# A change to a kernel

A Trainium2 kernel in raw Bass. Each change is traced through the code before it is run; then its result is given, and at the end why.

## The inputs

From the reference program:

~~~python
kernel_name = 'mk_lm_tower_d1_tok_ids256_r4_ffdf00'
~~~

The reference program's inputs, by name, type and shape:

~~~text
x: int32 [2, 2048]
mask_BS_i0_1: int32 [2, 2048]
itok_BS_0_299: int32 [2, 2048]
L0_tok_skill_w: float32 [21]
L0_tok_skill_b: float32 [21]
L0_tok_att_w: float32 [21]
L0_tok_att_b: float32 [21]
L0_tok_mast_w: float32 [22]
L0_tok_mast_b: float32 [22]
L0_tok_proj_w: float32 [64, 64]
L0_tok_proj_b: float32 [64]
L0_attn_W_in: float32 [256, 64]
L0_attn_conv_w: float32 [128, 128]
L0_attn_conv_b: float32 [128]
L0_attn_x_proj_w: float32 [2, 48, 128]
L0_attn_dt_w: float32 [2, 128, 16]
L0_attn_dt_b: float32 [2, 128]
L0_attn_A_logs: float32 [256, 16]
L0_attn_Ds: float32 [256]
L0_attn_ln_w: float32 [128]
L0_attn_ln_b: float32 [128]
L0_attn_W_out: float32 [64, 128]
L0_ffn_route_id: int32 [64]
L0_ffn_Wi: float32 [128, 64]
L0_ffn_bi: float32 [128]
L0_ffn_Wr: float32 [2, 16, 128, 128]
L0_ffn_br: float32 [2, 16, 128]
L0_ffn_Ws: float32 [2, 1, 128, 128]
L0_ffn_bs: float32 [2, 1, 128]
L0_ffn_Wo: float32 [64, 128]
L0_ffn_bo: float32 [64]
~~~

## The kernel

This version passes the check below. Parts that the changes do not touch are left out, as marked.

~~~python
from contextlib import ExitStack
import concourse.bass as bass
from concourse import mybir
F32 = mybir.dt.float32
BF16 = mybir.dt.bfloat16
I32 = mybir.dt.int32
U16 = mybir.dt.uint16
ALU = mybir.AluOpType
ACT = mybir.ActivationFunctionType
AX = mybir.AxisListType
ds = bass.ds
B, L = 2, 2048
NSK = 75
E = 64
DI = 128
K = 2
N = 16
# ... lines 18 to 23 left out
T = B * L
NC = T // 128
CB = L // 128
HC = 512
CQ = L // HC
NSEG = B * K * CQ
TB = HC // 128
PG = 32
NP = N // 2
NA = 2
# ... lines 34 to 39 stand in the diff
EPS = 1e-5
XMAX = 39.0
Q = T // HC
GQ = HC // TG
CF = {}
_at = 0
for _n, _w in (("iota", NSK), ("ident", 128), ("tri", 128), ("cen128", 128), ("one128", 128), ("one64", 128),
               ("m36", 2), ("mbr", 2), ("eid", 2), ("indf", CB * CB), ("id32", PG)):
    CF[_n] = (_at, _at + _w)
    _at += _w
CFW = _at
CBF = {"tri": (0, 128), "ind": (128, 128 + CB * CB), "ident": (128 + CB * CB, 256 + CB * CB)}
CBW = 256 + CB * CB
CHN = ["conv_b", "dt_b0", "dt_b1", "d0", "d1", "ln_w", "ln_b", "bi", "bo"]
def segment(s):
# ... lines 55 to 61 stand in the diff
        def sb(name, shape, dt=F32):
            return ctx.enter_context(nc.sbuf_tensor(name, shape, dt))
        def sem(name):
            return ctx.enter_context(nc.semaphore(name))
        ps = ctx.enter_context(nc.psum_tensor("ps", [128, 8, 512], F32))
        cf = sb("cf", [128, CFW])
        cbf = sb("cbf", [128, CBW], BF16)
# ... lines 69 to 71 left out
        pmean = sb("pmean", [DI, 4])
        win = sb("win", [E, 2 * DI])
        cvt = sb("cvt", [DI, DI])
        xb = sb("xb", [DI, K, N])
        xc = sb("xc", [DI, K * N])
        wdt = sb("wdt", [DI, K, DI])
        al = sb("al", [DI, K * N])
        na = sb("na", [DI, K * N])
        wou = sb("wou", [DI, 128])
# ... lines 81 to 90 left out
        dsum = sb("dsum", [DI, 1])
        eps = sb("eps", [128, 1])
        ysv = sb("ysv", [DI, CQ - 1, HC])
# ... lines 94 to 105 left out
        gx = sb("gx", [DI, FR])
        GC = 3 * 128
        g36 = sb("g36", [FR, GC], BF16)
        f36 = sb("f36", [FR, T], BF16)
        u = sb("u", [DI, T])
        z = sb("z", [DI, T])
        wall = z[:].rearrange("p (x l j) -> p x l j", x=NX, l=NL)
        dcen = sb("dcen", [DI, DI])
        dl = sb("dl", [DI, 3, HC])
# ... lines 115 to 128 stand in the diff
        f36n = big[0:FR, 8400:10448].bitcast(BF16)
        parts = big[:, 10448:11600].bitcast(BF16).rearrange("p (v c i j f) -> p v c i j f", v=2, c=NC, i=3, j=3)
        outer = big[:, 11600:12112].rearrange("p (f c) -> p f c", c=NC)
        outg = big[:, 12112:12624].rearrange("p (f c) -> p f c", c=NC)
        cm = big[0:CB, 12624:13648].bitcast(BF16)
        cmf = big[0:CB, 13648:15696]
        gwr = big[0:FR, 15696:15696 + GC]
        gwh = big[0:FR, 15696 + GC:15696 + 2 * GC].bitcast(BF16).rearrange("p (r c) -> p r c", r=2)
        xd = big[0:R, 16512:16768].rearrange("p (k d) -> p k d", k=K)
        dw = big[0:R, 16768:17024].rearrange("p (k d) -> p k d", k=K)
        br = big[0:BR, 17024:17280]
        brr = big[0:BR, 17280:17536]
        rest = big[:, 17536:17792].rearrange("p (v f) -> p v f", v=2)
        sq, rs, tt, hn, fa, fb = (hb[:, 0, 3 + 2 * w:5 + 2 * w, :] for w in range(6))
        fc = hb[:, 0, 0:2, :]
# ... lines 144 to 161 left out
        part_step, fts_ready, fts_copied = (sem(n) for n in ("part_step", "parts_t", "parts_t_copied"))
        xz_ready, xz_done = sem("xz_ready"), sem("xz_done")
        x_ready, x_min, x_exp, x_ln, x_delta, x_du = (sem(n) for n in (
            "dt_ready", "dt_clamped", "dt_exp", "dt_ln", "delta", "du"))
        dut_ready, dut_copied, bt_ready, d_built = (sem(n) for n in (
            "du_t", "du_t_copied", "b_t", "b_diag"))
        c_ready, c_copied, carried = sem("c_rows"), sem("c_rows_copied"), sem("carried")
        c_stored = [sem(f"c_stored{q}") for q in range(Q)]
        c_loaded = [sem(f"c_spread{r}") for r in range(NCR)]
        b_ready, b_copied, b_copied_v, a_ready, scan_done = (sem(n) for n in (
            "b_ready", "b_copied", "b_copied_vector", "a_ready", "scan_done"))
        p_done, sum_done, y_taken = (sem(n) for n in (
            "p_done", "sum_done", "y_taken"))
# ... lines 175 to 179 left out
        we_loaded = [[sem(f"experts_loaded{p}{half}") for half in range(2)] for p in range(2)]
        out_stored = sem("out_stored")
        W2, WDT = slice(0, FR), slice(FR, FR + K * DI)
        GX, GRAM = slice(WDT.stop, WDT.stop + FR), slice(WDT.stop + FR, WDT.stop + FR + NF * NF)
        def con(name, rows=128):
            a, b_ = CF[name]
            return cf[0:rows, a:b_]
        def chn(name, rows=128):
            i = CHN.index(name)
            return ch[0:rows, i:i + 1]
        def cb_view(ap):
            return ap.rearrange("p (b c) -> p c b", b=B)
        def taken(s):
            r = s % (2 * CQ)
# ... lines 194 to 201 stand in the diff
        def last(s):
            return HC - 1 if segment(s)[1] == 0 else 0
        def cbn(name, rows=128):
            a, b_ = CBF[name]
            return cbf[0:rows, a:b_]
        def opt_ge(eng, s, v, ok):
            if ok:
                eng.wait_ge(s, v)
        def experts(eng, q, p, half):
            for i in range(GQ // 2):
                g = half * (GQ // 2) + i
                e = eng.value_load(slot[0:1, ds(q * GQ + g, 1)], min_val=0, max_val=NX)
# ... lines 214 to 224 stand in the diff
            sp.dma_start(tk[:], tok).then_inc(s_tok, 16)
            sp.dma_start(cf[:, 0:NSK], consts[:, 0:NSK]).then_inc(s_iota, 16)
            sp.dma_start(cbf[:], constb.bitcast(BF16)).then_inc(s_cb, 16)
            sp.dma_start(cm[:], cmask.bitcast(BF16)).then_inc(s_cm, 16)
            sp.dma_start(cf[:, NSK:CFW], consts[:, NSK:CFW]).then_inc(s_con, 16)
            sp.dma_start(si[:], ws).then_inc(s_si, 16)
            for dst, src in ((al, alog), (wou, wout), (wi_, wit), (wo_, wo), (br, brb), (rtb, routeb), (rt, route)):
                sp.dma_start(dst[:], src).then_inc(s_late, 16)
            sp.dma_start(wall, wr.rearrange("x i l j -> i x l j")).then_inc(s_wall, 16)
            sp.wait_ge(si_ready, 1)
            sp.wait_ge(wall_summed, 1)
            sp.dma_start(wsum[0:NX].rearrange("x i l j -> i x l j"), wall).then_inc(wsum_stored, 16)
            sp.dma_start(wsum[NX], si[:]).then_inc(wsum_stored, 16)
            sp.wait_ge(route_step, 5)
            sp.wait_ge(wsum_stored, 32)
            for q in range(2):
                experts(sp, q, q, 0)
            for s in range(NSEG):
# ... lines 243 to 249 stand in the diff
                    opt_ge(sp, p_done, (blk - NCR + 1) * (CN // 2), blk >= NCR)
                    src = crow[q, k * N + i * CN:k * N + (i + 1) * CN, :].rearrange("n t -> (n t)")
                    sp.dma_start(cr[:, blk % NCR].rearrange("p n t -> p (n t)"), src.partition_broadcast(128)
                                 ).then_inc(c_loaded[blk % NCR], 16)
            with sp.Fori(0, Q // 2 - 1) as qq:
                for p in range(2):
                    sp.wait_ge(q_l1, 2 * qq + p + 1)
                    experts(sp, 2 * qq + p + 2, p, 0)
                for p in range(2):
                    sp.wait_ge(q_out, 2 * qq + p + 1)
                    sp.dma_start(out[:, ds((2 * qq + p) * HC, HC)], z[0:E, ds((2 * qq + p) * HC, HC)]
                                 ).then_inc(out_stored, 16)
            for q in (Q - 2, Q - 1):
                sp.wait_ge(q_out, q + 1)
                sp.dma_start(out[:, q * HC:(q + 1) * HC], z[0:E, q * HC:(q + 1) * HC]).then_inc(out_stored, 16)
            sp.wait_ge(out_stored, 16 * Q)
        @block.gpsimd
        def _(pool):
# ... lines 268 to 272 left out
            pool.tensor_tensor(wall, wall, si[:].unsqueeze(1).to_broadcast([HID, NX, NL, HID]), ALU.add
# ... lines 274 to 277 left out
                experts(pool, q, q, 1)
            def gained(s):
                pool.wait_ge(x_delta, s + 1)
                opt_ge(pool, dut_ready, s - 1, s > 1)
                pool.tensor_tensor(du[:, s % 2, :], dl[:, s % 3, :], u[:, tokens(s)], ALU.mult).then_inc(x_du, 1)
            def pair(s, j):
                at = s * NP + j
# ... lines 285 to 299 stand in the diff
                    pool.wait_ge(q_l1, 2 * qq + p + 1)
                    experts(pool, 2 * qq + p + 2, p, 1)
        @block.scalar
        def _(act):
            for dst, src in ((tm, tokm), (pt, projt), (win, wint), (cvt, convt), (xb, xbt), (xc, xct), (xd, xdt),
                             (dw, dtw), (ch, chan)):
                act.dma_start(dst[:], src).then_inc(s_w, 16)
            act.wait_ge(tot_ready, 1)
            act.activation(tot[:], ps[0:CB, 0, 0:B * NSK], ACT.Copy).then_inc(tot_sb, 1)
            act.preload_act_table_set("natural_log_exp_and_others")
            act.wait_ge(tot_ready, 2)
            act.activation(totr[:], ps[0:CB, 0, 256:256 + B * NSK], ACT.Copy).then_inc(tot_sb, 1)
            act.wait_ge(set1, 1)
            act.activation(w2[:], ps[0:E, 7, W2], ACT.Copy).then_inc(set1_sb, 1)
            act.activation(wdt[:], ps[:, 7, WDT].rearrange("p (k d) -> p k d", k=K), ACT.Copy).then_inc(set1_sb, 1)
            act.wait_ge(set2, 1)
            act.activation(gx[:], ps[:, 7, GX], ACT.Copy).then_inc(set2_sb, 1)
            act.activation(gram[:], ps[:, 7, GRAM], ACT.Copy).then_inc(gram_sb, 1)
            act.wait_ge(s_late, 16 * 7)
            act.activation(na[:], al[:], ACT.Exp).then_inc(exp_a, 1)
            act.wait_ge(exp_a, 1)
            act.activation(na[:], na[:], ACT.Copy, scale=-1.0).then_inc(neg_a, 1)
            act.wait_ge(ss_ready, 4)
            act.activation(ss[:, 2, :], ss[:, 1, :], ACT.Ln).then_inc(rstd_ready, 1)
            act.wait_ge(rstd_ready, 1)
            act.activation(ss[:, 0, :], ss[:, 2, :], ACT.Exp, scale=-0.5).then_inc(rstd_ready, 1)
            act.preload_act_table_set("silu_and_others")
            for w, (dst, bias) in enumerate(((u, chn("conv_b")), (z, 0.0))):
                if w == 1:
                    act.wait_ge(wsum_stored, 32)
                for i in range(Q):
                    act.wait_ge(xz_ready, w * Q + i + 1)
                    act.activation(dst[:, i * HC:(i + 1) * HC], ps[:, 4 + i % 4, :], ACT.Silu, bias=bias
                                   ).then_inc(xz_done, 1)
# ... lines 334 to 357 stand in the diff
                opt_ge(act, x_delta, s + 1, n == 0)
                opt_ge(act, scan_done, st - NA + 1, st >= NA)
                opt_ge(act, fts_copied, 8, n == 0 and s == 0)
                act.activation(ps[:, AB + st % NA, :], dl[:, s % 3, :], ACT.Exp, scale=na[:, k * N + n:k * N + n + 1]
                               ).then_inc(a_ready, 1)
            def take_y(s):
                _, k, q = segment(s)
                act.wait_ge(sum_done, N * (s + 1))
                act.activation(ysv[:, q % CQ, :] if k == 0 else u[:, tokens(s)], ps[:, YB, :], ACT.Copy
                               ).then_inc(y_taken, 1)
            def square(q):
                act.activation(sq[:, q % 2, :], u[:, q * HC:(q + 1) * HC], ACT.Square).then_inc(q_sq, 1)
            def early(n):
                for q in range(2):
# ... lines 372 to 378 stand in the diff
                        act.wait_ge(q_var, q + 1)
                        act.activation(rs[:, q, :], ps[:, early_var[q], :], ACT.Ln, bias=eps[:, 0:1]).then_inc(q_ln, 1)
                    elif step == 3:
                        act.wait_ge(q_ln, q + 1)
                        act.activation(rs[:, q, :], rs[:, q, :], ACT.Exp, scale=-0.5).then_inc(q_rs, 1)
                    elif step == 7:
                        act.wait_ge(q_o, q + 1)
                        act.activation(sq[E:128, q, :], ps[E:128, early_h1[q], :], ACT.Square).then_inc(q_sq2, 1)
                        act.activation(z[0:E, q * HC:(q + 1) * HC], ps[0:E, early_h1[q], :], ACT.Copy)
                    elif step == 9:
                        act.wait_ge(q_var2, q + 1)
                        act.activation(rs[E:128, q, :], ps[E:128, early_var[q], :], ACT.Ln, bias=eps[E:128, 0:1]
                                       ).then_inc(q_ln2, 1)
                    elif step == 10:
                        act.wait_ge(q_ln2, q + 1)
                        act.activation(rs[E:128, q, :], rs[E:128, q, :], ACT.Exp, scale=-0.5).then_inc(q_rs2, 1)
                    elif step == 13:
# ... lines 396 to 432 stand in the diff
            early(N)
            for q in (2, 3):
                square(q)
            take_y(NSEG - 1)
            def rstd(qq):
                for p in range(2):
                    act.wait_ge(q_var, 2 * qq + p + 1)
                    act.activation(rs[:, p, :], ps[:, bank_var[p], :], ACT.Ln, bias=eps[:, 0:1]).then_inc(q_ln, 1)
                for p in range(2):
                    act.wait_ge(q_ln, 2 * qq + p + 1)
                    act.activation(rs[:, p, :], rs[:, p, :], ACT.Exp, scale=-0.5).then_inc(q_rs, 1)
            def save_h1(qq):
# ... lines 445 to 447 left out
                for p in range(2):
                    act.activation(z[0:E, ds((2 * qq + p) * HC, HC)], ps[0:E, bank_h1[p], :], ACT.Copy)
            def rstd2(qq):
                for p in range(2):
                    act.wait_ge(q_var2, 2 * qq + p + 1)
                    act.activation(rs[E:128, p, :], ps[E:128, bank_var[p], :], ACT.Ln, bias=eps[E:128, 0:1]
                                   ).then_inc(q_ln2, 1)
                for p in range(2):
                    act.wait_ge(q_ln2, 2 * qq + p + 1)
                    act.activation(rs[E:128, p, :], rs[E:128, p, :], ACT.Exp, scale=-0.5).then_inc(q_rs2, 1)
            def relu_in(qq):
                for p in range(2):
                    act.wait_ge(q_w, 2 * qq + p + 1)
                    act.activation(fa[:, p, :], ps[:, bank_in[p], :], ACT.Relu, bias=chn("bi")).then_inc(q_f0, 1)
# ... lines 462 to 467 left out
            act.wait_ge(y_taken, taken(NSEG - 1))
            for qq in range(Q // 2 - 1):
# ... lines 470 to 476 left out
                if qq + 2 < Q // 2:
# ... lines 478 to 480 left out
            for p in range(2):
                relu0(Q - 2 + p, p)
            for p in range(2):
                relu1(Q - 2 + p, p)
        @block.vector
        def _(dve):
# ... lines 487 to 491 left out
            iot = con("iota").unsqueeze(1).unsqueeze(1).to_broadcast([128, CB, B, NSK])
# ... lines 493 to 507 left out
            dve.tensor_reduce(pmean[0:E + 1, 0:1], pt[:, 0:E], AX.X, ALU.add).then_inc(proj_c, 1)
# ... lines 509 to 511 left out
            dve.tensor_scalar(pt[:, E:2 * E], pt[:, 0:E], pmean[0:E + 1, 1:2], None, ALU.add).then_inc(proj_c, 1)
            dve.wait_ge(cum_used, 6)
            dve.tensor_reduce(cb_view(ft[:, 1, :]), prod[:, 0], AX.X, ALU.add).then_inc(feat, 1)
# ... lines 515 to 531 left out
            dve.tensor_tensor(si[:], si[:], con("ident").unsqueeze(1).to_broadcast([HID, NL, HID]), ALU.add
# ... lines 533 to 535 left out
            dve.tensor_reduce(cb_view(val[:, 2, :])[:, 0:9], prod[:, 1, 0:9], AX.X, ALU.add).then_inc(feat, 1)
# ... lines 537 to 540 left out
            dve.scalar_tensor_tensor(gwr[:], gwh[:, 0, :], con("m36", FR)[:, 0:1], gp, ALU.mult, ALU.add
# ... lines 542 to 546 left out
            dve.scalar_tensor_tensor(g36[:], gwh[:, 1, :], con("m36", FR)[:, 1:2], gwr[:], ALU.mult, ALU.add
# ... lines 548 to 550 left out
            dve.tensor_reduce(cb_view(val[:, 2, :])[:, 9:CB], prod[:, 1, 9:CB], AX.X, ALU.add).then_inc(feat, 1)
# ... lines 552 to 562 left out
            dve.tensor_reduce(ss[:, 0, :], outg[:].rearrange("p f c -> p c f"), AX.X, ALU.add).then_inc(ss_ready, 1)
            dve.wait_ge(ss_ready, 3)
            dve.tensor_scalar(ss[:, 1, :], ss[:, 0, :], 0.0, EPS, ALU.max, ALU.add).then_inc(ss_ready, 1)
# ... lines 566 to 584 left out
            for c0 in range(4):
                dve.wait_ge(fts_ready, c0 + 1)
                dve.tensor_copy(f36n[:, c0 * 1024:(c0 + 1) * 1024], ps[0:FR, c0, :].bitcast(BF16)
                                ).then_inc(fts_copied, 1)
            dve.wait_ge(s_late, 16 * 7)
            dve.tensor_tensor(dsum[:], chn("d0"), chn("d1"), ALU.add).then_inc(dsum_ready, 1)
            dve.wait_ge(dsum_ready, 1)
            dve.tensor_scalar(dcen[:], con("cen128"), dsum[:, 0:1], None, ALU.mult).then_inc(dcen_ready, 1)
            dve.tensor_reduce(pmean[:, 2:3], wou[:, 0:E], AX.X, ALU.add).then_inc(wou_step, 1)
# ... lines 594 to 596 left out
            dve.tensor_scalar(wou[:, E:2 * E], wou[:, 0:E], pmean[:, 3:4], None, ALU.add).then_inc(wou_step, 1)
            dve.tensor_copy(brh[:], br[:]).then_inc(bias_step, 1)
            dve.wait_ge(bias_step, 1)
            dve.scalar_tensor_tensor(brr[:], brh[:], con("mbr", BR)[:, 0:1], br[:], ALU.mult, ALU.add
# ... lines 601 to 604 left out
            dve.scalar_tensor_tensor(brp[:], brh[:], con("mbr", BR)[:, 1:2], brr[:], ALU.mult, ALU.add
                                     ).then_inc(bias_step, 1)
            dve.tensor_scalar(ohr[:], rtb[:], con("eid", BR)[:, 0:1], con("eid", BR)[:, 1:2], ALU.is_equal, ALU.max
# ... lines 608 to 615 left out
            dve.scalar_tensor_tensor(rtw[:, 3, :], rtw[:, 0, :], -float(NX), rtw[:, 2, :], ALU.add, ALU.mult
                                     ).then_inc(route_step, 1)
            dve.wait_ge(route_step, 4)
            dve.tensor_scalar(slot[:], rtw[:, 3, :], float(NX), None, ALU.add).then_inc(route_step, 1)
            for c0 in range(4):
                dve.wait_ge(fts_ready, 4 + c0 + 1)
                dve.tensor_copy(f36[:, c0 * 1024:(c0 + 1) * 1024], ps[0:FR, c0, :].bitcast(BF16)
                                ).then_inc(fts_copied, 1)
# ... lines 624 to 664 stand in the diff
                                       ).then_inc(scan_done, 1)
            def early(n):
                for q in range(2):
                    step = n - 1 - q
                    if step == 4:
                        dve.wait_ge(q_rs, q + 1)
                        dve.scalar_tensor_tensor(tt[:, q, :], u[:, q * HC:(q + 1) * HC], chn("ln_w"), rs[:, q, :],
                                                 ALU.mult, ALU.mult).then_inc(q_t1, 1)
                    elif step == 5:
                        dve.wait_ge(q_t1, q + 1)
                        dve.scalar_tensor_tensor(tt[:, q, :], tt[:, q, :], chn("ln_b"), z[:, q * HC:(q + 1) * HC],
                                                 ALU.add, ALU.mult).then_inc(q_t, 1)
                    elif step == 11:
                        dve.wait_ge(q_rs2, q + 1)
# ... lines 679 to 708 stand in the diff
                for p in range(2):
                    q = 2 * qq + p
                    dve.wait_ge(q_rs, q + 1)
                    dve.scalar_tensor_tensor(tt[:, p, :], u[:, ds(q * HC, HC)], chn("ln_w"), rs[:, p, :],
                                             ALU.mult, ALU.mult).then_inc(q_t1, 1)
                for p in range(2):
                    q = 2 * qq + p
                    dve.wait_ge(q_t1, q + 1)
                    dve.scalar_tensor_tensor(tt[:, p, :], tt[:, p, :], chn("ln_b"), z[:, ds(q * HC, HC)],
                                             ALU.add, ALU.mult).then_inc(q_t, 1)
# ... lines 719 to 723 left out
            def result(qq):
                for p in range(2):
                    q = 2 * qq + p
                    h = z[0:E, ds(q * HC, HC)]
                    dve.wait_ge(q_wo, q + 1)
                    dve.scalar_tensor_tensor(h, ps[0:E, bank_ffn[p], :], chn("bo", E), h, ALU.add, ALU.add
                                             ).then_inc(q_out, 1)
            with dve.Fori(0, Q // 2 - 1) as qq:
# ... lines 732 to 734 left out
            result(Q // 2 - 1)
        @block.tensor
        def _(pe):
# ... lines 738 to 742 left out
            def counts(w, g):
                t_in, m_in, data, before = ((cbn("tri"), cm, oh, tot), (con("tri"), cmf, ohq, totr))[w]
# ... lines 745 to 760 left out
            totals(ohq, con("indf"), 256)
# ... lines 762 to 764 left out
            for k in range(K):
                at = WDT.start + k * DI
                m = pe.matmul(ps[:, 7, at:at + DI], xd[:, k, :], dw[:, k, :], start=True, stop=True)
# ... lines 768 to 774 left out
            pe.matmul(ps[:, 7, GX], win[:, 0:DI], w2[:], start=True, stop=True)
            pe.matmul(ps[:, 7, GRAM], con("one64", E), wpair[:].rearrange("p f g -> p (f g)"),
# ... lines 777 to 781 left out
            pe.matmul(ps[0:FR, 0, 128:128 + DI], gx[:], cvt[:], start=True, stop=True)
            pe.matmul(ps[0:FR, 0, 128 + DI:128 + 2 * DI], w2[:], win[:, DI:2 * DI], start=True, stop=True
# ... lines 784 to 797 left out
            for w in range(2):
                wt = g36[:, 128 + w * DI:128 + (w + 1) * DI]
                for i in range(Q):
                    if w == 0 and i % 2 == 0:
                        pe.wait_ge(fts_copied, i // 2 + 1)
                    opt_ge(pe, xz_done, w * Q + i - 3, w * Q + i > 3)
                    pe.matmul(ps[:, 4 + i % 4, :], wt, f36n[:, i * HC:(i + 1) * HC], start=True, stop=True
                              ).then_inc(xz_ready, 1)
                    if w * Q + i in (3, 5, 7, 9):
                        c0 = (w * Q + i - 3) // 2
                        pe.wait_ge(part_step, 9)
                        pe.wait_ge(fts_copied, c0 + 1)
# ... lines 810 to 832 stand in the diff
                                     con("ident"))
                m.then_inc(dut_ready, 1)
            def b_t(s):
# ... lines 836 to 866 stand in the diff
                    pe.matmul(ps[:, YB, :], con("ident"), ysv[:, q % CQ, :], start=True, stop=False)
            def add_up(s, j):
                at = s * NP + j
# ... lines 870 to 876 stand in the diff
                    pe.wait_ge(q_sq, 2 * qq + p + 1)
                    pe.matmul(ps[:, bank_var[p], :], con("one128"), sq[:, p, :], start=True, stop=True
                              ).then_inc(q_var, 1)
            def attention_out(qq):
                for p in range(2):
                    q = 2 * qq + p
                    pe.wait_ge(q_t, q + 1)
                    pe.matmul(ps[:, bank_h1[p], :], wou[:], tt[:, p, :], start=True, stop=False)
                    pe.matmul(ps[:, bank_h1[p], :], g36[:, 0:128], f36[:, ds(q * HC, HC)], start=False, stop=True
                              ).then_inc(q_o, 1)
            def var2(qq):
                for p in range(2):
                    pe.wait_ge(q_sq2, 2 * qq + p + 1)
                    pe.matmul(ps[:, bank_var[p], :], con("one64")[E:128, :], sq[E:128, p, :], start=True, stop=True
# ... lines 891 to 896 left out
            def early(n):
                for q in range(2):
                    step = n - 1 - q
                    if step == 1:
                        pe.wait_ge(q_sq, q + 1)
                        pe.matmul(ps[:, early_var[q], :], con("one128"), sq[:, q, :], start=True, stop=True
                                  ).then_inc(q_var, 1)
                    elif step == 6:
# ... lines 905 to 907 left out
                        pe.matmul(ps[:, early_h1[q], :], g36[:, 0:128], f36[:, q * HC:(q + 1) * HC],
                                  start=False, stop=True).then_inc(q_o, 1)
                    elif step == 8:
                        pe.wait_ge(q_sq2, q + 1)
                        pe.matmul(ps[:, early_var[q], :], con("one64")[E:128, :], sq[E:128, q, :],
                                  start=True, stop=True).then_inc(q_var2, 1)
                    elif step == 12:
# ... lines 915 to 917 left out
            def layer(l, qq, p):
# ... lines 919 to 921 left out
                if l == 0:
                    if not isinstance(qq, int) or qq > 0:
                        pe.wait_ge(q_out, q - 1)
                    for half in range(2):
                        pe.wait_ge(we_loaded[p][half], 16 * (GQ // 2) * (qq + 1))
# ... lines 927 to 937 left out
            def both(qq):
# ... lines 939 to 941 left out
                attention_out(qq + 1)
                layer(1, qq, 1)
                var2(qq + 1)
                ffn_out(qq)
                if qq + 2 < Q // 2:
                    pe.wait_ge(q_ln2, 2 * qq + 4)
# ... lines 948 to 979 stand in the diff
                add_up(NSEG - 1, j)
            pe.wait_ge(bias_step, 5)
            var(1)
            for qq in range(Q // 2 - 1):
                both(qq)
            for l in range(2):
                for p in range(2):
                    layer(l, Q // 2 - 1, p)
            ffn_out(Q // 2 - 1)
def constants():
# ... lines 990 to 997 left out
    put("cen128", eye - np.float32(1 / DI))
    put("one128", np.full((128, 128), 1 / DI, np.float32))
# ... lines 1000 to 1009 left out
    put("id32", (i[:, None] % PG == np.arange(PG)[None, :]).astype(np.float32))
    cm = (np.arange(CB)[:, None, None] < np.arange(CB)[None, :, None]) * np.ones((1, 1, 128))
    cb = np.concatenate([cf[:, slice(*CF[n])] for n in ("tri", "indf", "ident")], 1)
    one = 0x3F80
    return cf, (cb * one).astype(np.uint16), (cm.reshape(CB, CB * 128) * one).astype(np.uint16)
def kernel(**inputs):
# ... lines 1016 to 1018 left out
    x = {n: np.asarray(v) for n, v in inputs.items()}
    a = {n[8:]: v for n, v in x.items() if n.startswith("L0_attn_")}
    f = {n[7:]: v for n, v in x.items() if n.startswith("L0_ffn_")}
    t = {n[7:]: v for n, v in x.items() if n.startswith("L0_tok_")}
# ... lines 1023 to 1036 left out
    arrays = {
        "tok": np.stack([toks(x["x"]), toks(x["mask_BS_i0_1"])], 1),
        "consts": cf, "constb": cb, "cmask": cm,
        "chan": np.stack([a["conv_b"], a["dt_b"][0], a["dt_b"][1], a["Ds"][:DI], a["Ds"][DI:], a["ln_w"], a["ln_b"],
# ... lines 1041 to 1044 left out
        "xbt": xp[:, R:R + N].transpose(2, 0, 1), "xct": xp[:, R + N:].transpose(2, 0, 1).reshape(DI, K * N),
        "xdt": xp[:, :R].transpose(1, 0, 2), "dtw": a["dt_w"].transpose(2, 0, 1),
        "alog": a["A_logs"].reshape(K, DI, N).transpose(1, 0, 2).reshape(DI, K * N),
# ... lines 1048 to 1052 left out
    arrays = {n: np.ascontiguousarray(v) for n, v in arrays.items()}
    nc = _bacc.Bacc("TRN2", target_bir_lowering=False, num_devices=1)
    args = [nc.dram_tensor(n, v.shape, mybir.dt.from_np(v.dtype), kind="ExternalInput").ap()
            for n, v in arrays.items()]
    args.append(nc.dram_tensor("wsum", (NX + 1, HID, NL, HID), F32, kind="Internal").ap())
    args.append(nc.dram_tensor("crow", (Q, K * N, HC), F32, kind="Internal").ap())
# ... lines 1059 to 1062 left out
~~~

## The check

Each version is built for the chip and then run in the instruction-level simulator with its race detector on. The run must end, and the outputs must be finite and agree with the reference within bounds. A version can fail by a data race, a semaphore race, a deadlock, NaN or inf, wrong values, a read of memory that it has not written, or a refusal by the build. The simulator fills memory that was never written with NaN and refuses most reads of bytes that still belong to an earlier tile. The race detector takes semaphore waits and drains, with what follows from them, as order. Queue order serves between TensorE's matmuls and transposes, except in the row-tile case below; on another engine it does not order a compute instruction's write after an earlier compute instruction's read, whatever the distance. It also counts as data races, when nothing orders them, two engines on one PSUM bank and 32-partition quadrant, reads included; two matmuls from different row tiles of one tiling mode into one bank and quadrant; and two Pool instructions in which different Q7 cores both read or both write the same 16 partitions, the cores being counted from each operand's start partition. A wait on an engine's compute instruction covers its earlier compute instructions. Most reads of SBUF or PSUM bytes last written under another tensor's name are refused, padding included.

## Change 1, to the kernel above

~~~diff
--- before.py
+++ after.py
@@ -34,6 +34,8 @@
 CN = 4
 CB_ = N // CN
 NCR = 3
+NPV = 3
+NH = N // 2
 NF = 4
 FR = 3 * 3 * NF
 BR = 96
@@ -55,7 +57,19 @@
     b, r = divmod(s, K * CQ)
     k = r // CQ
     return b, k, b * CQ + (r if k == 0 else K * CQ - 1 - r)
-COPY_AT = (2, 2, 3, 3, 5, 6, 6, 7, 9, 9, 10, 10, 12, 13, 13, 14)
+def bursts(s):
+    if s == 0:
+        return {1: (0, 3), 3: (1, 0), 6: (1, 1), 9: (1, 2), 13: (1, 3)}
+    return {n: (s + 1, i) for i, n in enumerate((0, 4, 8, 13))} if s + 1 < NSEG else {}
+def copies(s):
+    if s == 0:
+        at = {(0, 2): (0, 0, 0, 0), (0, 3): (2, 2, 2, 2), (1, 0): (4, 4, 5, 5), (1, 1): (7, 7, 8, 8),
+              (1, 2): (10, 10, 11, 11), (1, 3): (14, 14, 15, 15)}
+    elif s + 1 < NSEG:
+        at = {(s + 1, i): (4 * i + 2, 4 * i + 2, 4 * i + 3, 4 * i + 3) for i in range(4)}
+    else:
+        at = {}
+    return [(n, t, i, g) for (t, i), steps in at.items() for g, n in enumerate(steps)]
 def bass_lm_tower(nc, tok, consts, constb, cmask, chan, tokm, projt, wint, convt, xbt, xct, xdt, dtw, alog, wout, wit,
                   ws, wo, wr, brb, route, routeb, wsum, crow, out):
     with ExitStack() as ctx:
@@ -115,14 +129,14 @@
         du = sb("du", [DI, 2, HC])
         dut = sb("dut", [128, 2, TB, DI])
         bd = sb("bd", [128, TB, N, PG])
-        xe = sb("xe", [DI, 2, HC])
-        cst = sb("cst", [K * N, 2, HC])
+        xe = sb("xe", [DI, HC])
+        cst = sb("cst", [K * N, HC])
         carry = sb("carry", [DI, N])
-        NBIG = 2 * N * HC + 2 * 2 * HC + NCR * CN * HC
+        NBIG = 2 * N * HC + NPV * 2 * HC + NCR * CN * HC
         big = sb("big", [128, NBIG])
         hb = big[:, 0:2 * N * HC].rearrange("p (r n t) -> p r n t", r=2, n=N)
-        pv = big[:, 2 * N * HC:2 * N * HC + 4 * HC].rearrange("p (r n t) -> p r n t", r=2, n=2)
-        cr = big[:, 2 * N * HC + 4 * HC:NBIG].rearrange("p (r n t) -> p r n t", r=NCR, n=CN)
+        pv = big[:, 2 * N * HC:NBIG - NCR * CN * HC].rearrange("p (r n t) -> p r n t", r=NPV, n=2)
+        cr = big[:, NBIG - NCR * CN * HC:NBIG].rearrange("p (r n t) -> p r n t", r=NCR, n=CN)
         oh = big[:, 0:1200].bitcast(BF16).rearrange("p (c b s) -> p c b s", c=CB, b=B)
         ohq = big[:, 1200:3600].rearrange("p (c b s) -> p c b s", c=CB, b=B)
         prod = big[:, 3600:8400].rearrange("p (w c b s) -> p w c b s", w=2, c=CB, b=B)
@@ -194,8 +208,11 @@
             return (2 * CQ - 1) * (s // (2 * CQ)) + (r + 1 if r < CQ - 1 else max(r, CQ - 1))
         def rows_copied(s):
             return segment(s)[2] + 1
-        def copied(s, i):
-            return (i + 1) // 2 if s == 0 else N // 2 + (s - 1) * N + i
+        def copied(t, i, g):
+            b = 4 * t + i
+            return 2 * b + (g + 1) // 2 if b < 2 else 4 * (b - 1) + g
+        def carries(s, h):
+            return 2 * (s - s // CQ - 1) + h + 1
         def tokens(s):
             q = segment(s)[2]
             return slice(q * HC, (q + 1) * HC)
@@ -214,11 +231,17 @@
                 eng.dma_start(we[:, p * GQ + g, :, :], wsum[ds(e, 1)].rearrange("o i l j -> i (o l) j")
                               ).then_inc(we_loaded[p][half], 16)
         YB, AB, PB, SB_ = 0, 1, 1 + NA, 7
-        dt_bank = [PB + 1, PB + 2] + [SB_] * (NSEG - 2)
-        c_bank = [PB + 3] + [SB_] * (NSEG - 1)
-        dut_bank = [PB] + [SB_] * (NSEG - 1)
+        dt_bank = [AB, AB + 1] + [SB_] * (NSEG - 2)
+        c_bank = [YB] + [SB_] * (NSEG - 1)
+        dut_bank = [PB, YB] + [PB] * (NSEG - 2)
         bank_in, bank_var, bank_h1, bank_ffn = (0, 7), (1, 2), (3, 4), (5, 6)
         early_var, early_h1 = (3, 4), (5, 6)
+        def b_bank(g):
+            return ps[:, PB + g, :].rearrange("p (k n t) -> p n k t", k=2, n=NH)
+        def b_room(t, i, g):
+            half = i // 2
+            return hb[:, t % 2, half * NH:(half + 1) * NH, :].rearrange("p n (k t) -> p n k t", t=128)[
+                :, :, 2 * (i % 2):2 * (i % 2) + 2, g * PG:(g + 1) * PG]
         block = ctx.enter_context(nc.Block())
         @block.sync
         def _(sp):
@@ -243,7 +266,7 @@
                 _, k, q = segment(s)
                 if k == 0:
                     sp.wait_ge(c_copied, rows_copied(s))
-                    sp.dma_start(crow[q], cst[:, q % 2, :]).then_inc(c_stored[q], 16)
+                    sp.dma_start(crow[q], cst[:]).then_inc(c_stored[q], 16)
                     sp.wait_ge(c_stored[q], 16)
                 for i in range(CB_):
                     blk = s * CB_ + i
@@ -285,15 +308,15 @@
                 blk = s * CB_ + 2 * j // CN
                 n = 2 * j % CN
                 pool.wait_ge(c_loaded[blk % NCR], 16 * (blk // NCR + 1))
-                opt_ge(pool, sum_done, 2 * (at - 1), at > 1)
+                opt_ge(pool, sum_done, 2 * (at - NPV + 1), at >= NPV)
                 pool.wait_ge(scan_done, 2 * at + 2)
-                pool.tensor_tensor(pv[:, at % 2], hb[:, s % 2, 2 * j:2 * j + 2, :], cr[:, blk % NCR, n:n + 2, :],
+                pool.tensor_tensor(pv[:, at % NPV], hb[:, s % 2, 2 * j:2 * j + 2, :], cr[:, blk % NCR, n:n + 2, :],
                                    ALU.mult).then_inc(p_done, 1)
             gained(1)
             for s in range(NSEG):
                 for j in range(NP):
                     pair(s, j)
-                    if j == 2 and s + 2 < NSEG:
+                    if j == (3 if s == 0 else 2) and s + 2 < NSEG:
                         gained(s + 2)
             with pool.Fori(0, Q // 2 - 1) as qq:
                 for p in range(2):
@@ -334,24 +357,29 @@
             act.preload_act_table_set("natural_log_exp_and_others")
             def softplus(s):
                 act.wait_ge(x_min, s + 1)
-                act.activation(xe[:, s % 2, :], xe[:, s % 2, :], ACT.Exp).then_inc(x_exp, 1)
+                act.activation(xe[:], xe[:], ACT.Exp).then_inc(x_exp, 1)
                 act.wait_ge(x_exp, s + 1)
-                act.activation(xe[:, s % 2, :], xe[:, s % 2, :], ACT.Ln, bias=1.0).then_inc(x_ln, 1)
+                act.activation(xe[:], xe[:], ACT.Ln, bias=1.0).then_inc(x_ln, 1)
             def copy_c(s):
                 q = segment(s)[2]
                 act.wait_ge(c_ready, rows_copied(s))
-                opt_ge(act, c_stored[q - 2], 16, q > 1)
-                act.activation(cst[:, q % 2, :], ps[0:K * N, c_bank[s], :], ACT.Copy).then_inc(c_copied, 1)
+                opt_ge(act, c_stored[q - 1], 16, q > 0)
+                act.activation(cst[:], ps[0:K * N, c_bank[s], :], ACT.Copy).then_inc(c_copied, 1)
             def copy_dut(s):
                 act.wait_ge(dut_ready, s + 1)
-                opt_ge(act, b_ready, (s - 1) * N, s > 1)
+                opt_ge(act, b_ready, 4 * 4 * (s - 1), s > 1)
                 act.activation(dut[:, s % 2].rearrange("p c d -> p (c d)"), ps[:, dut_bank[s], :], ACT.Copy
                                ).then_inc(dut_copied, 1)
-            def copy_b(s, i):
-                act.wait_ge(b_ready, s * N + i + 1)
-                act.activation(hb[:, s % 2, :, i * PG:(i + 1) * PG],
-                               ps[:, PB + i % 4, :].rearrange("p (n t) -> p n t", n=N), ACT.Copy
-                               ).then_inc(b_copied, 1)
+            def copy_b(t, i, g):
+                if t > 1 and i % 2 == 0 and g == 0:
+                    act.wait_ge(p_done, (t - 2) * NP + NP // 2 * (i // 2 + 1))
+                    opt_ge(act, carried, carries(t - 1, i // 2), (t - 1) % CQ != 0)
+                act.wait_ge(b_ready, 4 * (4 * t + i) + g + 1)
+                act.activation(b_room(t, i, g), b_bank(g), ACT.Copy).then_inc(b_copied, 1)
+            def carry_on(s, h):
+                act.wait_ge(scan_done, s * N + NH * (h + 1))
+                act.activation(carry[:, h * NH:(h + 1) * NH], hb[:, s % 2, h * NH:(h + 1) * NH, last(s + 1)], ACT.Copy
+                               ).then_inc(carried, 1)
             def decay(st):
                 s, n = divmod(st, N)
                 k = segment(s)[1]
@@ -372,7 +400,7 @@
                     step = n - 1 - q
                     if step == 0:
                         act.wait_ge(p_done, (NSEG - 1) * NP - 1)
-                        act.wait_ge(carried, NSEG - 1 - (NSEG - 1) // CQ)
+                        act.wait_ge(carried, carries(NSEG - 1, 1))
                         act.wait_ge(y_taken, 2 * CQ - 1)
                         square(q)
                     elif step == 2:
@@ -396,37 +424,37 @@
                         act.wait_ge(q_w, q + 1)
                         act.activation(fa[:, q, :], ps[:, early_var[q], :], ACT.Relu, bias=chn("bi")).then_inc(q_f0, 1)
             softplus(0)
-            softplus(1)
             copy_c(0)
             copy_dut(0)
             act.wait_ge(neg_a, 1)
             act.wait_ge(eps_set, 1)
             decay(0)
-            for i in range(0, N, 2):
-                copy_b(0, i)
+            for g in (0, 2):
+                copy_b(0, 0, g)
+            softplus(1)
+            for g in (0, 2):
+                copy_b(0, 1, g)
             copy_c(1)
-            copy_dut(1)
             for s in range(NSEG):
                 for n in range(N):
                     if s * N + n + 1 < NSEG * N:
                         decay(s * N + n + 1)
                     if n == 0 and s % CQ != 0:
-                        act.wait_ge(scan_done, s * N)
-                        act.activation(carry[:], hb[:, (s - 1) % 2, :, last(s)], ACT.Copy).then_inc(carried, 1)
+                        carry_on(s - 1, 1)
+                    if n == 9 and (s + 1) % CQ != 0:
+                        carry_on(s, 0)
+                    if n == 1 and s == 0:
+                        copy_dut(1)
                     if n == 4 and s > 0 and s % (2 * CQ) != CQ:
                         take_y(s - 1)
-                    if n == 4 and s + 2 < NSEG:
+                    if n == (6 if s == 0 else 5) and s + 2 < NSEG:
                         softplus(s + 2)
-                    for i in range(N):
-                        if COPY_AT[i] == n and s + 1 < NSEG:
-                            if i == 0:
-                                act.wait_ge(p_done, s * NP)
-                                act.wait_ge(scan_done, s * N + 3)
-                                opt_ge(act, carried, s - s // CQ, s % CQ != 0)
-                            copy_b(s + 1, i)
-                    if n == 8 and s + 2 < NSEG and segment(s + 2)[1] == 0:
+                    for step, t, i, g in copies(s):
+                        if step == n:
+                            copy_b(t, i, g)
+                    if n == (10 if s == 0 else 9) and s + 2 < NSEG and segment(s + 2)[1] == 0:
                         copy_c(s + 2)
-                    if n == 11 and s + 2 < NSEG:
+                    if n == 12 and s + 2 < NSEG:
                         copy_dut(s + 2)
                     if s == NSEG - 1:
                         early(n)
@@ -624,41 +652,33 @@
             def clamped(s):
                 k = segment(s)[1]
                 dve.wait_ge(x_ready, s + 1)
-                opt_ge(dve, x_delta, s - 1, s > 1)
-                dve.tensor_scalar(xe[:, s % 2, :], ps[:, dt_bank[s], :], chn(f"dt_b{k}"), XMAX,
+                opt_ge(dve, x_delta, s, s > 0)
+                dve.tensor_scalar(xe[:], ps[:, dt_bank[s], :], chn(f"dt_b{k}"), XMAX,
                                   ALU.add, ALU.min).then_inc(x_min, 1)
             def delta(s):
                 k = segment(s)[1]
                 dve.wait_ge(x_ln, s + 1)
                 dve.scalar_tensor_tensor(dl[:, s % 3, :], ps[:, dt_bank[s], :], chn(f"dt_b{k}"),
-                                         xe[:, s % 2, :], ALU.add, ALU.max).then_inc(x_delta, 1)
+                                         xe[:], ALU.add, ALU.max).then_inc(x_delta, 1)
             def diagonal(s, i):
-                at = s * TB + i
                 dve.wait_ge(bt_ready, s + 1)
-                opt_ge(dve, b_ready, 4 * (at - TB + 1), at >= TB)
+                opt_ge(dve, b_ready, 4 * (4 * (s - 1) + 3 + i // 2), s > 0)
                 dve.tensor_tensor(bd[:, i], ps[:, SB_, i * N:(i + 1) * N].unsqueeze(2).to_broadcast([128, N, PG]),
                                   con("id32").unsqueeze(1).to_broadcast([128, N, PG]), ALU.mult).then_inc(d_built, 1)
-            def copy_b0(i):
-                dve.wait_ge(b_ready, i + 1)
-                dve.tensor_copy(hb[:, 0, :, i * PG:(i + 1) * PG],
-                                ps[:, PB + i % 4, :].rearrange("p (n t) -> p n t", n=N)
-                                ).then_inc(b_copied_v, 1)
+            def copy_b0(i, g):
+                dve.wait_ge(b_ready, 4 * i + g + 1)
+                dve.tensor_copy(b_room(0, i, g), b_bank(g)).then_inc(b_copied_v, 1)
             def scan(s, n):
                 k = segment(s)[1]
                 st = s * N + n
                 def way(ap):
                     return ap if k == 0 else ap[:, ::-1]
-                if n == 0:
-                    dve.wait_ge(b_copied, copied(s, N))
-                    opt_ge(dve, b_copied_v, N // 2, s == 0)
-                if s % CQ == 0:
-                    initial = 0.0
-                elif n < 3:
-                    dve.wait_ge(scan_done, (s - 1) * N + n + 1)
-                    initial = hb[:, (s - 1) % 2, n, last(s):last(s) + 1]
-                else:
-                    opt_ge(dve, carried, s - s // CQ, n == 3)
-                    initial = carry[:, n:n + 1]
+                half = n // NH
+                if n % NH == 0:
+                    dve.wait_ge(b_copied, copied(s, 2 * half + 1, 4))
+                    opt_ge(dve, b_copied_v, 4, st == 0)
+                    opt_ge(dve, carried, carries(s, half), s % CQ != 0)
+                initial = 0.0 if s % CQ == 0 else carry[:, n:n + 1]
                 dve.wait_ge(a_ready, st + 1)
                 h = way(hb[:, s % 2, n, :])
                 dve.tensor_tensor_scan(h, way(ps[:, AB + st % NA, :]), h, initial, ALU.mult, ALU.add
@@ -679,30 +699,34 @@
                         dve.tensor_tensor(hn[E:128, q, :], ps[E:128, early_h1[q], :], rs[E:128, q, :], ALU.mult
                                           ).then_inc(q_hn, 1)
             clamped(0)
-            clamped(1)
             diagonal(0, 0)
             diagonal(0, 1)
             delta(0)
             dve.wait_ge(x_delta, 1)
             dve.tensor_tensor(du[:, 0, :], dl[:, 0, :], u[:, tokens(0)], ALU.mult).then_inc(x_du, 1)
+            clamped(1)
             diagonal(0, 2)
             diagonal(0, 3)
+            for g in (1, 3):
+                copy_b0(0, g)
+            for g in (1, 3):
+                copy_b0(1, g)
             delta(1)
-            for i in range(1, N, 2):
-                copy_b0(i)
-            for i in range(TB - 1):
-                diagonal(1, i)
             for s in range(NSEG):
                 for n in range(N):
                     scan(s, n)
-                    if n == 0 and s + 1 < NSEG:
-                        diagonal(s + 1, TB - 1)
-                    if n == 2 and s + 2 < NSEG:
+                    if s == 0 and n < 4:
+                        diagonal(1, n)
+                    if n == 0 and 0 < s < NSEG - 1:
+                        diagonal(s + 1, 3)
+                    if n == (5 if s == 0 else 3) and s + 2 < NSEG:
                         clamped(s + 2)
-                    if n == 6 and s + 2 < NSEG:
+                    if n == (8 if s == 0 else 7) and s + 2 < NSEG:
                         delta(s + 2)
-                    if n > N - TB and s + 2 < NSEG:
-                        diagonal(s + 2, n - N + TB - 1)
+                    if n == (12 if s == 0 else 11) and s + 2 < NSEG:
+                        diagonal(s + 2, 0)
+                    if n > 13 and s + 2 < NSEG:
+                        diagonal(s + 2, n - 13)
                     if s == NSEG - 1:
                         early(n)
             def gated(qq):
@@ -810,23 +834,26 @@
                         parts_t(0, c0)
             def dt(s):
                 if s < 2:
-                    pe.wait_ge(xz_done, 2 * Q - 3 + s)
+                    pe.wait_ge(fts_copied, 8)
+                    pe.wait_ge(xz_done, 2 * Q - 3)
                 else:
                     pe.wait_ge(d_built, TB * s)
                 pe.matmul(ps[:, dt_bank[s], :], wdt[:, segment(s)[1], :], u[:, tokens(s)], start=True, stop=True
                           ).then_inc(x_ready, 1)
             def c_rows(s):
-                if s == 0:
-                    pe.wait_ge(xz_done, 2 * Q - 1)
-                elif s == 1:
+                if s == 1:
                     pe.wait_ge(d_built, TB)
-                else:
+                elif s > 1:
                     pe.wait_ge(x_delta, s + 1)
                 pe.matmul(ps[0:K * N, c_bank[s], :], xc[:], u[:, tokens(s)], start=True, stop=True
                           ).then_inc(c_ready, 1)
             def du_t(s):
-                opt_ge(pe, fts_copied, 8, s == 0)
-                opt_ge(pe, c_copied, rows_copied(s), s > 0 and segment(s)[1] == 0)
+                if s == 0:
+                    pe.wait_ge(xz_done, 2 * Q)
+                elif s == 1:
+                    pe.wait_ge(c_copied, 1)
+                else:
+                    pe.wait_ge(b_copied, copied(s - 1, 2, 1))
                 pe.wait_ge(x_du, s + 1)
                 for i in range(TB):
                     m = pe.transpose(ps[:, dut_bank[s], i * 128:(i + 1) * 128], du[:, s % 2, i * 128:(i + 1) * 128],
@@ -836,31 +863,34 @@
                 _, k, q = segment(s)
                 if s == 0:
                     pe.wait_ge(xz_done, 2 * Q)
+                elif k == 0:
+                    pe.wait_ge(c_copied, rows_copied(s))
                 else:
-                    pe.wait_ge(dut_copied, s + 1)
+                    pe.wait_ge(x_delta, s + 1)
                 for i in range(TB):
                     m = pe.matmul(ps[:, SB_, i * N:(i + 1) * N], u[:, q * HC + i * 128:q * HC + (i + 1) * 128],
                                   xb[:, k, :], start=True, stop=True)
                 m.then_inc(bt_ready, 1)
-            def b_parts(s, blk):
-                if s == 0 and blk == 0:
-                    pe.wait_ge(x_delta, 2)
-                    pe.wait_ge(c_copied, 1)
-                elif blk > 0:
-                    opt_ge(pe, b_copied_v, 2 * blk, s == 0)
-                    pe.wait_ge(b_copied, copied(s, 4 * blk))
-                else:
-                    opt_ge(pe, b_copied_v, N // 2, s == 1)
-                    pe.wait_ge(b_copied, copied(s - 1, N))
-                pe.wait_ge(dut_copied, s + 1)
-                pe.wait_ge(d_built, s * TB + blk + 1)
-                for g in range(4):
-                    rows = slice(g * PG, (g + 1) * PG)
-                    pe.matmul(ps[:, PB + g, :], dut[rows, s % 2, blk, :], bd[rows, blk].rearrange("p n t -> p (n t)"),
-                              start=True, stop=True).then_inc(b_ready, 1)
+            def burst(t, i):
+                if t + i > 0:
+                    was = (t, i - 1) if i > 0 else (t - 1, 3)
+                    opt_ge(pe, b_copied_v, 2 * i, t == 0 and i < 3)
+                    pe.wait_ge(b_copied, copied(*was, 4))
+                pe.wait_ge(dut_copied, t + 2 if i == 3 and 0 < t < NSEG - 1 else t + 1)
+                pe.wait_ge(d_built, t * TB + 2 * (i % 2) + 2)
+                ns = slice(i // 2 * NH, (i // 2 + 1) * NH)
+                for k in range(2):
+                    blk = 2 * (i % 2) + k
+                    for g in range(4):
+                        rows = slice(g * PG, (g + 1) * PG)
+                        m = pe.matmul(ps[:, PB + g, k * NH * PG:(k + 1) * NH * PG], dut[rows, t % 2, blk, :],
+                                      bd[rows, blk, ns].rearrange("p n t -> p (n t)"), start=True, stop=True)
+                        if k == 1:
+                            m.then_inc(b_ready, 1)
             def begin_y(s):
                 _, k, q = segment(s)
                 opt_ge(pe, y_taken, taken(s - 1), s > 0)
+                opt_ge(pe, dut_copied, 2, s == 0)
                 if k == 0:
                     pe.matmul(ps[:, YB, :], dcen[:], u[:, tokens(s)], start=True, stop=False)
                 else:
@@ -870,7 +900,7 @@
                 pe.wait_ge(p_done, at + 1)
                 for w in range(2):
                     stop = j == NP - 1 and w == 1 and s % (2 * CQ) != CQ - 1
-                    pe.matmul(ps[:, YB, :], con("cen128"), pv[:, at % 2, w, :], start=False, stop=stop
+                    pe.matmul(ps[:, YB, :], con("cen128"), pv[:, at % NPV, w, :], start=False, stop=stop
                               ).then_inc(sum_done, 1)
             def var(qq):
                 for p in range(2):
@@ -948,32 +978,36 @@
                     var(qq + 2)
                 ffn_in(qq + 1)
             dt(0)
+            b_t(0)
+            c_rows(0)
             dt(1)
-            c_rows(0)
-            b_t(0)
             du_t(0)
-            for blk in range(TB):
-                b_parts(0, blk)
+            burst(0, 0)
             c_rows(1)
             du_t(1)
+            burst(0, 1)
             b_t(1)
+            burst(0, 2)
             pe.wait_ge(dcen_ready, 1)
+            sum_at = {5: 0, 6: 1, 8: 2, 10: 3, 12: 4, 14: 5}
             for s in range(NSEG):
                 for n in range(N):
-                    if n == 1 and s + 2 < NSEG:
+                    if n in (0, 2) and s > 0:
+                        add_up(s - 1, NP - 2 + n // 2)
+                    if n in bursts(s):
+                        burst(*bursts(s)[n])
+                    if n == (4 if s == 0 else 1) and s + 2 < NSEG:
                         dt(s + 2)
-                    if n % 2 == 0 and s * NP + n // 2 >= 2:
-                        if n == 4 and s % (2 * CQ) != CQ:
-                            begin_y(s)
-                        add_up(*divmod(s * NP + n // 2 - 2, NP))
-                    if n in (1, 4, 8, 11) and s + 1 < NSEG:
-                        b_parts(s + 1, (1, 4, 8, 11).index(n))
-                    if n == 7 and s + 2 < NSEG and segment(s + 2)[1] == 0:
+                    if n == 5 and s % (2 * CQ) != CQ:
+                        begin_y(s)
+                    if n == 10 and s + 2 < NSEG:
+                        b_t(s + 2)
+                    if n == (9 if s == 0 else 8) and s + 2 < NSEG and segment(s + 2)[1] == 0:
                         c_rows(s + 2)
-                    if n == 9 and s + 2 < NSEG:
+                    if n in sum_at:
+                        add_up(s, sum_at[n])
+                    if n == 11 and s + 2 < NSEG:
                         du_t(s + 2)
-                    if n == 12 and s + 2 < NSEG:
-                        b_t(s + 2)
                     if s == NSEG - 1:
                         early(n)
             for j in range(NP - 2, NP):
~~~

### Trace

1. The diff, hunk by hunk.
   - Constants: `NPV = 3`, `NH = 8`, tables `bursts` and `copies`.
   - Buffers: `xe` and `cst` go from two slots to one; `pv` from two to three inside `big`.
   - `copied(t, i, g)` and `carries(s, h)` redefine counts of `b_copied` and `carried`.
   - Banks: `dt_bank` starts at banks 1, 2; `c_bank[0]` is 0; `dut_bank` is 3, 0, then 3. `b_bank` and `b_room` are new views.
   - SP: the store reads `cst[:]`. Pool: `pv` slot by `at % NPV`, `sum_done` count, `gained` position.
   - ACT: `softplus`, `copy_c`, `copy_dut`, `copy_b`, `carry_on`, and the order of the prologue and loop.
   - DVE: `clamped`, `delta`, `diagonal`, `copy_b0`, `scan`, prologue and loop order.
   - PE: waits of `dt`, `c_rows`, `du_t`, `b_t`, `begin_y`; `burst` replaces `b_parts`; `add_up` slot; prologue and loop order.

2. Space. `xe` loses 512 fp32, 2048 bytes; `cst` loses 2048 bytes. `NBIG` goes from 24576 to 16384 + 3072 + 6144 = 25600, plus 4096 bytes. The net is zero. `pv` covers 16384 to 19456 and `cr` 19456 to 25600. The printed setup views end at 17792, inside `pv` slots 0 and 1, so slot 2 and `cr` meet none of them.

3. Count of `b_copied`. ACT copies g = 0, 2 for bursts (0,0) and (0,1), then all four. `copied(0,0,4)` = 2, `copied(0,1,4)` = 4, `copied(0,2,4)` = 8, `copied(1,0,4)` = 16. ACT's real tally is 2, 4, 8, 12, 16. The four DVE copies count on `b_copied_v`. The formulas match.

4. Single `cst`. `copy_c(1)` waits `c_stored[0]` at 16 before overwriting. SP reaches that store on `c_copied` 1 and then waits for it. `copy_c(2)` needs `c_stored[1]`, issued after block 3's load, which needs `p_done` 2, hence `scan_done` 4; ACT asks at n = 10 of segment 0, later than those decays. No cycle lies in this part.

5. Bank 3 shared by `du_t` and the bursts. `du_t(2)` at n = 11 waits `copied(1, 2, 1)` = 21, the copy of burst (1,2) g = 0. `burst(1, 3)` at n = 13 waits `dut_copied` 3, the emptying of that transpose. Middle trip: with t = 6, i = 3, `t + 2` = 8 covers `copy_dut(7)`. The last t takes `t + 1`, as no further transpose exists. The handover holds.

6. Can `decay(1)` overwrite bank 2 before `delta(1)` reads it, now that `dt_bank[1]` is `AB + 1`? `decay(1)` has n = 1 and st = 1, so neither the `x_delta` wait nor the `scan_done` wait applies. Its order must come from earlier ACT waits. ACT has before it `copy_b(0, 1, 2)`, which waits `b_ready` 4·1 + 2 + 1 = 7. That needs `burst(0, 1)`, issued on PE after `du_t(1)`, which executes `pe.wait_ge(x_du, s + 1)`, here 2. The second `x_du` comes from Pool's `gained(1)`, behind `pool.wait_ge(x_delta, s + 1)`, here 2, the completion of `delta(1)`. So the bank write is ordered after `delta(1)`. The same chain makes `burst(0, 1)` depend on `delta(1)`, and the DVE order therefore needs tracing.

7. The DVE prologue after the change is: `clamped(0)`, `diagonal(0, 0)`, `diagonal(0, 1)`, `delta(0)`, the wait on `x_delta` 1, the product into `du[:, 0, :]`, `clamped(1)`, `diagonal(0, 2)`, `diagonal(0, 3)`, `copy_b0(0, 1)`, `copy_b0(0, 3)`, `copy_b0(1, 1)`, `copy_b0(1, 3)`, `delta(1)`. The line `delta(1)` stands in the diff as context below the added loops.

8. The PE prologue is: `dt(0)`, `b_t(0)`, `c_rows(0)`, `dt(1)`, `du_t(0)`, `burst(0, 0)`, `c_rows(1)`, `du_t(1)`, `burst(0, 1)`, `b_t(1)`, `burst(0, 2)`. Running both with numbers:
   - `dt(0)` gives `x_ready` 1; `clamped(0)` gives `x_min` 1; `softplus(0)` gives `x_ln` 1; `delta(0)` gives `x_delta` 1; the DVE product gives `x_du` 1.
   - `du_t(0)` passes with `x_du` 1 and gives `dut_ready` 1; `copy_dut(0)` gives `dut_copied` 1.
   - `burst(0, 0)` passes with `d_built` 2 and gives `b_ready` 4, one increment per g at k = 1.
   - `clamped(1)` gives `x_min` 2; the last two diagonals bring `d_built` to 4; `c_rows(1)` passes.
   - `copy_b0(0, 1)` waits `b_ready` 2 and `copy_b0(0, 3)` waits 4; both pass, so `b_copied_v` is 2.
   - `copy_b0(1, 1)` executes `dve.wait_ge(b_ready, 4 * i + g + 1)` = 6. `b_ready` stands at 4.
   - PE stands at `du_t(1)`: `c_copied` 1 is met, but `x_du` 2 is not.

9. Does anything else supply the missing increments? `x_du` is raised by the DVE product, once, and by `gained`. Pool's first call is `gained(1)`, waiting for `x_delta` 2. `x_delta` is raised only in `delta`, and `delta(1)` sits behind `copy_b0(1, 1)` on DVE. `b_ready` 5 and above come only from bursts after `du_t(1)`. ACT cannot help: after `copy_b(0, 0, 2)` it runs `softplus(1)` and stops at `copy_b(0, 1, 0)`, waiting `b_ready` 5. The cycle closes: DVE waits for `burst(0, 1)`, PE before it waits for Pool, Pool waits for `delta(1)`, and that is queued behind DVE's wait.

10. Can an engine step past its blocked wait? The Trainium skill's PSUM page gives strict FIFO for VectorE; the tensor-engine page lets PE pull only LDWEIGHTS ahead, while matmuls start and complete in program order. `wait_ge` precedes each blocked instruction, so no reordering releases the cycle.

11. Does a race come earlier? `dt(0)` waits `fts_copied` 8 before banks 0 to 3 are reused, `b_t(0)` and `du_t(0)` wait `xz_done` 16, and `clamped(1)` rewrites `xe` after waiting `x_delta` 1. The burst writes banks 3 to 6 after `copy_dut(0)` has emptied bank 3. `decay(0)` enters bank 1 only after `x_delta` 1. No unordered pair appears before the stall.

12. Weighing: the buffer and bank handovers examined hold. The four-engine wait cycle in the prologue does not depend on timing and is reached before the first scan. The forecast is a hang, certain on every schedule.

Verdict before the run: it deadlocks (chance of passing: 2 in 100).

### Result

The version deadlocked.

~~~text
DeadlockException: Deadlock detected!
simulate(): machine quiescent with 19 timeline(s) still parked — deadlock:
  core 0 I-1474: parked on SemWait { wait: SyncWait { sync_type: semaphore, id: 170, ant_name: Some("b_ready"), wait_mode: sem_ge_imm, wait_value: Some(5), wait_reg: None }, receive_overhead_ns: 8 }
  core 0 I-191: parked on SemWait { wait: SyncWait { sync_type: semaphore, id: 175, ant_name: Some("p_done"), wait_mode: sem_ge_imm, wait_value: Some(2), wait_reg: None }, receive_overhead_ns: 0 }
  core 0 I-3054: parked on SemWait { wait: SyncWait { sync_type: semaphore, id: 170, ant_name: Some("b_ready"), wait_mode: sem_ge_imm, wait_value: Some(6), wait_reg: None }, receive_overhead_ns: 7 }
  core 0 I-4224: parked on SemWait { wait: SyncWait { sync_type: semaphore, id: 151, ant_name: Some("du"), wait_mode: sem_ge_imm, wait_value: Some(2), wait_reg: None }, receive_overhead_ns: 29 }
[cut]
~~~

## Trying a fix

Steps 7 to 9 already found this cycle. I-1474 is ACT's `copy_b(0, 1, 0)` at `b_ready` 5, I-3054 DVE's `copy_b0(1, 1)` at 6, I-4224 PE's `du_t(1)` at `du` 2; I-191, at `p_done` 2, fits SP's block 3. The list is cut. This repair lets `delta(1)` run before DVE asks for `burst(0, 1)`.

~~~diff
--- before.py
+++ after.py
@@ -710,7 +710,7 @@
             for g in (1, 3):
                 copy_b0(0, g)
+            delta(1)
             for g in (1, 3):
                 copy_b0(1, g)
-            delta(1)
             for s in range(NSEG):
                 for n in range(N):
~~~

`delta(1)` now needs only `x_ln` 2, from `softplus(1)`, which stands after ACT's copies of `burst(0, 0)`. It raises `x_delta` to 2, Pool raises `x_du` to 2, and PE reaches `burst(0, 1)`, so `b_ready` 8 serves both engines. No count or buffer changes. Traced through segment 1, the bank handovers and waits close. The remaining risk is a race that the early stall hid, in the later loop or the left-out lines. Chance of passing: 87 in 100.

The patched version passed the check.

The passing run confirms that the prologue wait cycle is gone and that it hid no second fault that the check finds; the patched version was not run on a chip. The patch cures the fault and adds no order that the program did not already need: `burst(0, 1)`, and so its copies, already had to follow `delta(1)` through `du_t(1)`. `delta(1)` could also stand before the `copy_b0(0, g)` loop, since the ACT waits in front of `softplus(1)` need `b_ready` only to 3; that placement was not run.

## Why change 1 failed

A wait in an engine's queue can be met only by increments that do not depend on what stands behind it in that queue. This follows from each engine meeting its waits in program order, on which step 10 rests. Before the change `delta(1)` preceded the whole `copy_b0` loop, so no `b_ready` wait stood in front of it. A chip would hang too, since no other instruction raises these semaphores.

The trace in hindsight. The forecast was right, and steps 7 to 9 decided it. The message as printed shows the waits of DVE, PE, ACT and SP, but not Pool's wait for `x_delta` 2, nor the counts reached; those come from the code.

Step 12 is false in "four-engine wait cycle": the cycle has three engines, DVE, PE and Pool, as step 9 itself lays out. ACT only waits on it.

The chain of step 6 holds in the code: bank 2 is ordered through `du_t(1)`, and the patched version keeps that path. The handovers of step 5 and the second and third `copy_c` of step 4 lie after the stall and were not reached in the failing version. The patched version keeps the lines they quote and passed.

To carry over. When calls are reordered on an engine, list the queue of each engine it exchanges semaphores with, in order, and run the counts until every wait that the new order can affect is passed. When a call is then moved to break a cycle, check which later access, such as `decay(1)` on a reused bank, was ordered only through it.
